# A change to a kernel

A Trainium2 kernel in Tile. Each change is traced through the code before it is run; then its result is given, and at the end why.

## The inputs

From the reference program:

~~~python
kernel_name = 'mk_hybrid_d1_jaxref_r4_5c9068'
~~~

The reference program's inputs, by name, type and shape:

~~~text
L0_attn_a_x: float32 [4, 1024, 256]
L0_attn_a_ln_gamma: float32 [256]
L0_attn_a_ln_beta: float32 [256]
L0_attn_a_w_qkv: float32 [256, 768]
L0_attn_a_b_qkv: float32 [768]
L0_attn_a_w_out: float32 [256, 256]
L0_attn_a_b_out: float32 [256]
L0_attn_b_Wk: float32 [64, 256]
L0_attn_b_Wv: float32 [64, 256]
L0_attn_b_Wq: float32 [64, 256]
L0_attn_b_Wo: float32 [256, 64]
L0_attn_b_ckw: float32 [64, 4]
L0_attn_b_ckb: float32 [64]
L0_attn_b_cvw: float32 [64, 4]
L0_attn_b_cvb: float32 [64]
L0_attn_b_cqw: float32 [64, 4]
L0_attn_b_cqb: float32 [64]
L0_attn_b_mW1: float32 [64, 64]
L0_attn_b_mW2: float32 [64, 64]
L0_attn_b_aW: float32 [64, 256]
L0_attn_b_ab: float32 [64]
L0_attn_b_eW: float32 [64, 256]
L0_attn_b_eb: float32 [64]
L0_attn_b_tW: float32 [64, 256]
L0_attn_b_tb: float32 [64]
L0_attn_b_norm_g: float32 [256]
L0_attn_b_gW: float32 [256, 256]
L0_attn_b_gb: float32 [256]
L0_ffn_weight: float32 [256, 256]
~~~

## The kernel

This version passes the check below. Parts that the changes do not touch are left out, as marked.

~~~python
from collections import deque
from contextlib import ExitStack
import concourse.bass as bass
import concourse.tile as tile
from concourse import mybir
from concourse.masks import make_identity
from concourse._compat import with_exitstack
F32 = mybir.dt.float32
AF = mybir.ActivationFunctionType
ALU = mybir.AluOpType
AX = mybir.AxisListType
PSUM = bass.MemoryType.PSUM
DRAM = bass.MemoryType.DRAM
P = 128
B, S, C = 4, 1024, 256
NT = S // P
H, HD = 16, 16
SL = 32
NG = H // 4
KR = HD + 1
VW = 8 * KR + SL - KR
D = 64
N5 = 512
EPS_LN = 1e-5
BLOCKS = ((0, 512), (512, 256), (768, 256))
@with_exitstack
def tile_hybrid(ctx: ExitStack, tc: tile.TileContext, x, ln_gamma, ln_beta, w_qkv, b_qkv, w_out, b_out,
                Wk, Wv, Wq, Wo, ckw, ckb, cvw, cvb, cqw, cqb, mW1, mW2, aW, ab, eW, eb, tW, tb,
                norm_g, gW, gb, ffn_w, out):
    nc = tc.nc
    V, G, A = nc.vector, nc.gpsimd, nc.scalar
    T = nc.tensor
    keep = ctx.enter_context(tc.tile_pool(name="keep", bufs=1))
    small = ctx.enter_context(tc.tile_pool(name="small", bufs=4))
    drk = ctx.enter_context(tc.tile_pool(name="drk", bufs=1, space=DRAM))
    drp = ctx.enter_context(tc.tile_pool(name="drp", bufs=2, space=DRAM))
    ident = keep.tile([P, P], F32, name="ident")
    make_identity(nc, ident)
    nhalf = keep.tile([P, 8], F32, name="nhalf")
    G.memset(nhalf, -0.5)
    X = keep.tile([P, B, NT, C], F32, name="X")
    ffn = keep.tile([P, 2, C], F32, name="ffn")
    wo = keep.tile([P, 2, C], F32, name="wo")
    dq = [drk.tile([C, S], F32, name=f"dq{b}") for b in range(B)]
    dk = [drk.tile([C, S], F32, name=f"dk{b}") for b in range(B)]
    dv = [drk.tile([2, P, NT, VW], F32, name=f"dv{b}") for b in range(B)]
    dh = [drk.tile([P, 2, B, P], F32, name=f"dh{c}") for c in range(NT)]
    dzer = drk.tile([NG, N5], F32, name="dzer")
    def rsqrt(src, n, scale, eps, name):
        t = small.tile([P, 8], F32, tag="rs_in", name=f"rsi_{name}")
        r = small.tile([P, 8], F32, tag="rs_out", name=f"rso_{name}")
        V.tensor_scalar(t[:, :n], src, float(scale), float(eps), ALU.mult, ALU.add)
        G.tensor_tensor(out=r[:, :n], in0=t[:, :n], in1=nhalf[:, :n], op=ALU.pow)
        return r
    def norm_stats(src, n, name):
        st = small.tile([P, 4, 6], F32, tag="ln_st", name=f"st_{name}")
        mv = small.tile([P, 4, 2], F32, tag="ln_mv", name=f"mv_{name}")
        for i in range(n):
            V.bn_stats(st[:, i, :], src[i])
            V.bn_aggr(mv[:, i, :], st[:, i, :])
        r = rsqrt(mv[:, :n, 1], n, 1.0, EPS_LN, name)
        nb = small.tile([P, 4], F32, tag="ln_nb", name=f"nb_{name}")
        G.tensor_mul(nb[:, :n], mv[:, :n, 0], r[:, :n])
        G.tensor_scalar(nb[:, :n], nb[:, :n], -1.0, None, ALU.mult)
        return r, nb
    def norm_apply(dst, src, rn, n):
        r, nb = rn
        for i in range(n):
            A.activation(dst[i], src[i], AF.Identity, scale=r[:, i : i + 1], bias=nb[:, i : i + 1])
    def row(src):
        return src.rearrange("(o c) -> o c", o=1).partition_broadcast(P)
    def flat(t):
        return t.rearrange("p b t -> p (b t)")
    cst = ctx.enter_context(tc.tile_pool(name="cst2", bufs=1))
    wvk = cst.tile([P, 2, P], F32, name="wvk")
    wqq = cst.tile([P, 2, P], F32, name="wqq")
    wae = cst.tile([P, 2, P], F32, name="wae")
    wt = cst.tile([P, 2, D], F32, name="wt")
    woT = cst.tile([D, C], F32, name="woT")
    gwT = cst.tile([P, 2, C], F32, name="gwT")
    gb_bc = cst.tile([P, C], F32, name="gb_bc")
    cw_vk = cst.tile([P, 5], F32, name="cw_vk")
    cw_qq = cst.tile([P, 5], F32, name="cw_qq")
    b_ae = cst.tile([P, 1], F32, name="b_ae")
    b_t = cst.tile([P, 1], F32, name="b_t")
    off = cst.tile([P, 2], F32, name="off")
    ident4 = cst.tile([P, 4, P], F32, name="ident4")
    oa = cst.tile([D, P], F32, name="oa")
    oe = cst.tile([P, P], F32, name="oe")
    ot = cst.tile([P, 2], F32, name="ot")
    j1 = cst.tile([P, P], F32, name="j1")
    j2 = cst.tile([P, P], F32, name="j2")
    thn = cst.tile([P, NT, B], F32, name="thn")
    fe = cst.tile([P, B, P], F32, name="fe")
    x1 = cst.tile([P, B, P], F32, name="x1")
    stp = ctx.enter_context(tc.tile_pool(name="stp", bufs=2))
    xsp = ctx.enter_context(tc.tile_pool(name="xsp", bufs=1))
    def new_state(c):
        s1 = stp.tile([P, B, 2, D], F32, tag="s1", name=f"s1_{c}")
        s2 = stp.tile([P, B, D], F32, tag="s2", name=f"s2_{c}")
        w2 = stp.tile([D, B, D], F32, tag="w2", name=f"w2_{c}")
        return s1, s2, w2
    state = new_state(0)
    slp = ctx.enter_context(tc.tile_pool(name="slp", bufs=1))
    vp = ctx.enter_context(tc.tile_pool(name="vp", bufs=2))
    ngp = ctx.enter_context(tc.tile_pool(name="ngp", bufs=2))
    ptp = ctx.enter_context(tc.tile_pool(name="ptp", bufs=4))
    epp = ctx.enter_context(tc.tile_pool(name="epp", bufs=1))
    psp = ctx.enter_context(tc.tile_pool(name="psp", bufs=1, space=PSUM))
    ring = ctx.enter_context(tc.tile_pool(name="ring", bufs=7, space=PSUM))
    pools = {"a": ctx.enter_context(tc.tile_pool(name="asp", bufs=8))}
    taken = [0]
    def mps(shape, name):
        taken[0] += 1
        return ring.tile(shape, F32, tag="m", name=name)
    kslots = [slp.tile([P, S], F32, name=f"kslot{i}") for i in range(5)]
    qslots = [slp.tile([P, N5], F32, name=f"qslot{i}") for i in range(3)]
    ngs = [slp.tile([P, SL], F32, name=f"ng{i}") for i in range(2)]
    def extra(t):
        return t.rearrange("(i r) n -> i r n", r=SL)[:, HD, :]
    units = [
        (k, b, tuple(range(g, g + N5 // w)))
        for k, (t0, w) in enumerate(BLOCKS)
        for b in range(B)
        for g in range(0, NG, N5 // w)
    ]
    U = len(units)
    vals, kS, qS, aS = {}, {}, {}, {}
    k_slot = {}
    for u, (k, b, gs) in enumerate(units):
        for e in range(len(gs)):
            k_slot[u, e] = len(k_slot) % len(kslots)
    def load_keys(u, groups):
        if u >= U:
            return
        k, b, gs = units[u]
        for e in groups:
            if e >= len(gs) or (u, e) in kS:
                continue
            kt = kS[u, e] = kslots[k_slot[u, e]]
            for i in range(4):
                h = 4 * gs[e] + i
                nc.sync.dma_start(kt[SL * i : SL * i + HD, :], dk[b][HD * h : HD * h + HD, :])
    def load_queries(u):
        if u >= U or u in qS:
            return
        k, b, gs = units[u]
        t0, w = BLOCKS[k]
        q = qS[u] = qslots[u % 3]
        nc.sync.dma_start(extra(q), dzer)
        for e, g in enumerate(gs):
            for i in range(4):
                h = 4 * g + i
                nc.sync.dma_start(
                    q[SL * i : SL * i + HD, e * w : (e + 1) * w], dq[b][HD * h : HD * h + HD, t0 : t0 + w]
                )
    def load_values(u):
        k, b, gs = units[u]
        if (k, b, gs[0] // 2) not in vals:
            v = vals[k, b, gs[0] // 2] = vp.tile([P, NT, VW], F32, tag="v", name=f"v_{u}")
            nc.sync.dma_start(v, dv[b][gs[0] // 2])
    nms = {}
    def maxima(u, n, pr):
        k, b, gs = units[u]
        j, hf = n // 2, n % 2
        kt = kS[u, j * len(gs) // 4]
        if u not in nms:
            nms[u] = ngp.tile([P, 2, 4, 4], F32, tag="nm", name=f"nm_{u}")
        for e in range(2):
            o = SL * (2 * pr + e)
            ps = mps([P, N5], f"mx_{u}_{n}_{pr}")
            T.matmul(
                ps, lhsT=qS[u][o : o + SL, j * P : (j + 1) * P], rhs=kt[o : o + SL, hf * N5 : (hf + 1) * N5],
                start=True, stop=True,
            )
            V.tensor_reduce(nms[u][:, hf, 2 * pr + e, j : j + 1], ps, AX.X, ALU.max, negate=True)
    def maxima_rows(u):
        ng = ngs[u % 2]
        V.tensor_tensor(
            out=ng[:, 0:16], in0=nms[u][:, 0].rearrange("p i j -> p (i j)"),
            in1=nms[u][:, 1].rearrange("p i j -> p (i j)"), op=ALU.min,
        )
        nt = ngp.tile([P, SL], F32, tag="nt", name=f"nt_{u}")
        V.transpose(nt, ng)
        d = drp.tile([4, SL, SL], F32, tag="d", name=f"d_{u}")
        nc.sync.dma_start(d.rearrange("k c r -> (k c) r"), nt)
        for i in range(4):
            nc.sync.dma_start(
                qS[u][SL * i + HD : SL * i + KR, :].rearrange("o (j k r) -> o j k r", k=4, r=SL),
                d[:, 4 * i : 4 * i + 4, :].rearrange("k j r -> j k r").unsqueeze(0),
            )
    pts = {}
    def scores(u, kc, pr):
        k, b, gs = units[u]
        w = BLOCKS[k][1]
        pt = pts[u, kc, pr] = ptp.tile([P, 2, N5], F32, tag="pt", name=f"pt_{u}_{kc}_{pr}")
        for e in range(2):
            o = SL * (2 * pr + e)
            ps = mps([P, N5], f"sc_{u}_{kc}_{pr}")
            for g in range(len(gs)):
                T.matmul(
                    ps[:, g * w : (g + 1) * w], lhsT=kS[u, g][o : o + SL, kc * P : (kc + 1) * P],
                    rhs=qS[u][o : o + SL, g * w : (g + 1) * w], start=True, stop=True, skip_group_check=True,
                )
            A.activation(pt[:, e, :], ps, AF.Exp, scale=1.0 / HD**0.5)
    avs = {}
    def weigh(u, kc, parts):
        k, b, gs = units[u]
        if kc == 0 and parts[0] == 0:
            avs[u] = psp.tile([P, N5], F32, tag="av", name=f"av_{u}")
        v = vals[k, b, gs[0] // 2]
        w = N5 // 2
        for part in parts:
            for i in range(4):
                o = (4 * (gs[part * len(gs) // 2] % 2) + i) * KR
                T.matmul(
                    avs[u][SL * i : SL * (i + 1), part * w : (part + 1) * w],
                    lhsT=v[:, kc, o : o + SL],
                    rhs=pts[u, kc, i // 2][:, i % 2, part * w : (part + 1) * w],
                    start=kc == 0 and part == 0, stop=kc == NT - 1, skip_group_check=True,
                )
        if kc == NT - 1 and parts[-1] == 1:
            a = pools["a"].tile([P, N5], F32, tag="a", name=f"a_{u}")
            V.tensor_copy(a, avs[u])
            for e, g in enumerate(gs):
                wb = BLOCKS[k][1]
                aS[k, b, g] = a[:, e * wb : (e + 1) * wb]
    xs_of = {}
    def finish(b, t):
# ... lines 230 to 233 left out
        at = epp.tile([P, 2, H, HD], F32, tag="at", name=f"at_{n}")
        for e in ts:
            tp = mps([P, H, SL], f"tp_{n}_{e}")
            for g in range(NG):
                T.transpose(
# ... lines 239 to 241 left out
            rd = small.tile([P, H], F32, tag="rd", name=f"rd_{n}_{e}")
            V.reciprocal(rd, tp[:, :, 0])
            V.tensor_tensor(
                out=at[:, e], in0=tp[:, :, 1:KR], in1=rd.unsqueeze(2).to_broadcast([P, H, HD]), op=ALU.mult
            )
            yield 1
        av = at.rearrange("p e h d -> p e (h d)")
        def turned(src, name):
            ps = mps([P, 2, 2, P], f"{name}p_{n}")
            for e in ts:
                for cc in range(2):
                    T.transpose(ps[:, cc, e, :], src[:, e, cc * P : (cc + 1) * P], ident)
            dst = epp.tile([P, 2, 2, P], F32, tag="tT", name=f"{name}_{n}")
            A.copy(dst, ps)
            return dst
        def times(srcT, w, name):
            ps = mps([P, 2, C], f"{name}_{n}")
            for e in ts:
                for cc in range(2):
                    T.matmul(ps[:, e, :], lhsT=srcT[:, cc, e, :], rhs=w[:, cc, :], start=cc == 0, stop=cc == 1)
            return ps
        def normed(name):
            src = [X[:, b, t + e, :] for e in ts]
            hn = epp.tile([P, 2, C], F32, tag="hn", name=f"{name}_{n}")
            rn = norm_stats(src, 2, f"{name}{n}")
            yield 1
            norm_apply([hn[:, e, :] for e in ts], src, rn, 2)
            return hn
# ... lines 270 to 281 left out
        for e in ts:
            nc.sync.dma_start(dh[t + e][:, :, b, :], hdT[:, :, e, :])
        yield 1
        if k not in xs_of:
            xs_of[k] = xsp.tile([P, BLOCKS[k][1] // P, 2, P], F32, tag="xs", name=f"xs_{k}")
        hf = slice(D * (b // 2), D * (b // 2) + D)
        tps = mps([P, 2, P], f"tps_{n}")
# ... lines 289 to 291 left out
        yield 1
    carry = {}
    lanes = {"finish": [], "memory": [], "outputs": [], "before": []}
    at = {"half": 0}
    def start(lane, gen, key=None):
        lanes[lane].append([gen, at["half"], key])
    def piece(lane):
        w = lanes[lane][0]
        gap = next(w[0], None)
        if gap is None:
            lanes[lane].pop(0)
        else:
            w[1] = at["half"] + gap
    def beside(most):
        at["half"] += 1
        for lane in lanes:
            while lanes[lane] and lanes[lane][0][1] <= at["half"] and most > 0:
                n = taken[0]
                piece(lane)
                most -= taken[0] > n
    def through(lane, first=lambda key: True):
        while lanes[lane] and first(lanes[lane][0][2]):
            piece(lane)
    def theta(k):
        xs = xs_of.pop(k)
        n = BLOCKS[k][1] // P
        for h in range(0, n, 2):
            xh = xs[:, h : h + 2].rearrange("p c b t -> p (c b t)")
            u = pools["wk"].tile([P, N5], F32, tag="w", name=f"u_{k}_{h}")
            V.scalar_tensor_tensor(out=u, in0=xh, scalar=-1.0, in1=xh, op0=ALU.mult, op1=ALU.min)
            A.activation(u, u, AF.Exp)
            w = pools["wk"].tile([P, N5], F32, tag="w", name=f"w_{k}_{h}")
            V.tensor_scalar(w, u, 1.0, None, ALU.add)
            yield 1
            V.scalar_tensor_tensor(out=u, in0=w, scalar=-1.0, in1=u, op0=ALU.add, op1=ALU.subtract)
            A.activation(w, w, AF.Ln)
            G.tensor_sub(w, w, u)
            V.scalar_tensor_tensor(out=w, in0=xh, scalar=0.0, in1=w, op0=ALU.max, op1=ALU.add)
            yield 2
            ps = mps([P, 2, 2, 2], f"thp_{k}_{h}")
            for c in range(2):
                for b in range(2):
                    o = (2 * c + b) * P
                    T.matmul(ps[:, c, :, b], lhsT=w[:, o : o + P], rhs=ot, start=True, stop=True)
            c0 = BLOCKS[k][0] // P + h
            V.tensor_scalar(
                thn[:, c0 : c0 + 2, :], ps.rearrange("p c h b -> p c (h b)"), -0.01, None, ALU.mult
            )
            yield 1
    def load_hid(c):
        t = pools["hid"].tile([P, 2, B, P], F32, tag="hid", name=f"hid_{c}")
        nc.sync.dma_start(t, dh[c])
        return t
    hids = {}
    def chunk(c, box):
        wk, lp = pools["wk"], pools["lp"]
        full = [P, B, P]
        def work(name):
            return wk.tile(full, F32, tag="w", name=f"{name}_{c}")
        def own(name, shape=full, tag=None):
            return lp.tile(shape, F32, tag=tag or name, name=f"{name}_{c}")
        hidT = hids[c]
        def projected(w, name):
            ps = mps(full, f"{name}_{c}")
            for cc in range(2):
                T.matmul(ps, lhsT=w[:, cc, :], rhs=hidT[:, cc], start=cc == 0, stop=cc == 1)
            return ps
        got = {}
        for what, w, cw in (("vk", wvk, cw_vk), ("qq", wqq, cw_qq)):
            ps = projected(w, f"{what}ps")
            r = wk.tile([P, B, P + 3], F32, tag="w", name=f"r{what}_{c}")
            if c == 0:
                G.memset(r[:, :, 0:3], 0.0)
            else:
                G.tensor_copy(r[:, :, 0:3], carry[what])
            A.copy(r[:, :, 3:], ps)
            carry[what] = small.tile([P, B, 3], F32, tag=f"cy{what}", name=f"cy{what}_{c}", bufs=2)
            G.tensor_copy(carry[what], r[:, :, P : P + 3])
            y = got[what] = own(what)
            A.activation(y, r[:, :, 0:P], AF.Identity, scale=cw[:, 0:1], bias=cw[:, 4:5])
            for j in range(1, 4):
                V.scalar_tensor_tensor(
                    out=y, in0=r[:, :, j : j + P], scalar=cw[:, j : j + 1], in1=y, op0=ALU.mult, op1=ALU.add
                )
            yield 1
        vk, qq = got["vk"], got["qq"]
        ps = projected(wae, "aeps")
        sg = work("sg")
        A.activation(sg, ps, AF.Tanh, bias=b_ae, scale=0.5)
        yield 1
        ps = mps(full, f"natp_{c}")
# ... lines 383 to 386 left out
        sq = wk.tile([P, B, D], F32, tag="w", name=f"sqk_{c}")
        G.tensor_mul(sq, nat[:, :, D:], nat[:, :, D:])
        kk = small.tile([P, B], F32, tag="kk", name=f"kk_{c}")
        V.tensor_reduce(kk, sq, AX.X, ALU.add)
        yield 1
        pa = mps(full, f"pa_{c}")
        T.matmul(flat(pa), lhsT=oa, rhs=flat(sg)[:D, :], start=True, stop=True)
        oma = own("oma", tag="m1")
        A.activation(oma, pa, AF.Identity, bias=off[:, 0:1])
        yield 1
        pe = mps(full, f"pe_{c}")
        T.matmul(flat(pe), lhsT=oe[D:, :], rhs=flat(sg)[D:, :], start=True, stop=True)
        eta = own("eta", tag="m2")
        A.activation(eta, pe, AF.Identity, bias=off[:, 1:2])
# ... lines 401 to 404 left out
        def scan(dst, factor, added, r=slice(0, P)):
            V.tensor_tensor_scan(
                out=flat(dst)[r, :], data0=flat(factor)[r, :], data1=flat(added)[r, :], initial=0.0,
                op0=ALU.mult, op1=ALU.add,
            )
# ... lines 410 to 416 left out
        el = small.tile([P, B], F32, tag="el", name=f"el_{c}")
# ... lines 418 to 425 left out
        ps = mps(full, f"kqp_{c}")
# ... lines 427 to 432 left out
        if not last:
            lT = small.tile([P, B], F32, tag="lT", name=f"lT_{c}")
            G.tensor_copy(lT, ls[:, :, P - 1])
            mT = small.tile([P, B], F32, tag="mT", name=f"mT_{c}")
# ... lines 437 to 441 left out
            for name, j, au, xe in (("d1", j1, au1, x1[:, :, P - 1 : P]), ("d2", j2, au2, el.unsqueeze(2))):
                d = own(name)
                t = work(f"{name}t")
                h = slice(0, D) if name == "d1" else slice(D, P)
                G.tensor_mul(d, j.unsqueeze(1).to_broadcast(full), au[:, :, P - 1 : P].to_broadcast(full))
                G.tensor_mul(t[h], ident.unsqueeze(1).to_broadcast(full)[h], xe[h].to_broadcast([D, B, P]))
                G.tensor_add(d[h], d[h], t[h])
                ds.append(d)
            d1, d2 = ds
        yield 1
        s1, s2, w2 = box["state"]
        zT = mps([D, B, P], f"zT_{c}")
        for b in range(B):
            T.matmul(zT[:, b, :], lhsT=s1[D:, b, 0, :], rhs=vk[D:, b, :], start=True, stop=True)
        aT = own("aT", [D, B, P])
        A.activation(aT, zT, AF.Tanh, scale=0.5)
        V.scalar_tensor_tensor(out=aT, in0=aT, scalar=1.0, in1=zT, op0=ALU.add, op1=ALU.mult)
        yield 1
        zn = mps([P, B, D], f"zn_{c}")
        for b in range(B):
            T.matmul(zn[:, b, :], lhsT=vk[D:, b, :], rhs=s1[D:, b, 0, :], start=True, stop=True)
        dra = own("dra", [P, 3, B, D])
        sn = own("sn", [P, B, D])
        A.activation(sn, zn, AF.Tanh, scale=0.5)
        V.scalar_tensor_tensor(out=dra[:, 2], in0=sn, scalar=1.0, in1=zn, op0=ALU.add, op1=ALU.mult)
        t1 = own("t1", [P, B, D])
        V.scalar_tensor_tensor(out=t1, in0=sn, scalar=-1.0, in1=dra[:, 2], op0=ALU.add, op1=ALU.mult)
        V.scalar_tensor_tensor(out=t1, in0=t1, scalar=-0.5, in1=sn, op0=ALU.mult, op1=ALU.add)
        yield 2
        prT = mps([D, B, P], f"prT_{c}")
        for b in range(B):
            T.matmul(prT[:, b, :], lhsT=s2[:D, b, :], rhs=aT[:, b, :], start=True, stop=True)
        rT = own("rT", [D, B, P], tag="sq")
        V.scalar_tensor_tensor(out=rT, in0=prT, scalar=0.5, in1=vk[:D], op0=ALU.mult, op1=ALU.subtract)
        yield 1
        prn = mps([P, B, D], f"prn_{c}")
        for b in range(B):
            T.matmul(prn[:, b, :], lhsT=aT[:, b, :], rhs=s2[:D, b, :], start=True, stop=True)
        V.scalar_tensor_tensor(
            out=dra[:, 1], in0=prn, scalar=0.5, in1=nat[:, :, :D], op0=ALU.mult, op1=ALU.subtract
# ... lines 482 to 484 left out
        for b in range(B):
            T.matmul(da[:, b, :], lhsT=rT[:, b, :], rhs=w2[:, b, :], start=True, stop=True)
        V.scalar_tensor_tensor(out=dra[:, 0], in0=t1, scalar=1.0, in1=da, op0=ALU.add, op1=ALU.mult)
        sq = own("sq", [P, 3, B, D])
        A.activation(sq, dra, AF.Square)
        ss = small.tile([P, 3, B], F32, tag="ss", name=f"ss_{c}")
        V.tensor_reduce(ss, sq, AX.X, ALU.add)
        n2 = small.tile([P, B], F32, tag="n2", name=f"n2_{c}")
# ... lines 493 to 498 left out
        wt_ = small.tile([P, B], F32, tag="wt", name=f"wt_{c}")
        V.scalar_tensor_tensor(out=wt_, in0=n2, scalar=1.0, in1=thn[:, c, :], op0=ALU.min, op1=ALU.mult)
        dzw = own("dzw", [P, B, 2, D])
        wb = wt_.unsqueeze(2).to_broadcast([P, B, D])
# ... lines 503 to 505 left out
        V.tensor_mul(rw, dra[:, 1], wb)
        if not last:
            al = work("al")
            for t, o in ((mT, 0), (lT, D)):
                G.tensor_mul(al[:, :, o : o + D], dra[:, 2], t.unsqueeze(2).to_broadcast([P, B, D]))
        yield 3
        if not last:
            after = new_state(c + 1)
            p2 = mps([P, B, D], f"p2_{c}")
            for b in range(B):
                T.matmul(p2[:, b, :], lhsT=d2[:, b, :], rhs=s2[:, b, :], start=True, stop=False)
                T.matmul(p2[:, b, :], lhsT=al[:, b, :], rhs=rw[:, b, :], start=False, stop=True)
            A.copy(after[1], p2)
            yield 1
            p1 = mps([P, B, D], f"p1_{c}")
            for b in range(B):
                T.matmul(p1[:, b, :], lhsT=d1[:, b, :], rhs=s1[:, b, 0, :], start=True, stop=False)
                T.matmul(p1[:, b, :], lhsT=kl[:, b, :], rhs=dzw[:, b, 0, :], start=False, stop=True)
            V.tensor_copy(after[0][:, :, 0, :], p1)
            A.copy(after[0][:, :, 1, :], p1)
            yield 1
        hp_ = mps(full, f"hp_{c}")
        for b in range(B):
            T.matmul(hp_[:, b, :], lhsT=s1[:, b].rearrange("p e o -> p (e o)"), rhs=qq[:, b, :], start=True, stop=False)
            T.matmul(
                hp_[:, b, :], lhsT=dzw[:, b].rearrange("p e o -> p (e o)"), rhs=kqm[:, b, :], start=False, stop=True
            )
        h = own("h", tag="m1")
        A.activation(h, hp_, AF.Tanh, scale=0.5)
        V.scalar_tensor_tensor(out=h, in0=h, scalar=1.0, in1=hp_, op0=ALU.add, op1=ALU.mult)
        hau = own("hau", tag="m2")
        G.tensor_mul(hau, h, au2)
        if not last:
            pw = mps([D, B, D], f"pw_{c}")
            for b in range(B):
                T.transpose(pw[:, b, :], after[1][:D, b, :], ident[:D, :D])
            A.copy(after[2], pw)
            box["state"] = after
        yield 1
        ah = mps(full, f"ah_{c}")
        for b in range(B):
            T.matmul(ah[:, b, :], lhsT=aT[:, b, :], rhs=h[:D, b, :], start=True, stop=True)
        ahm = work("ahm")
        V.tensor_mul(ahm, ah, ms)
        yield 1
        through("outputs")
        rp = mps([D, B, P], f"rp_{c}")
        for b in range(B):
            T.matmul(rp[:, b, :], lhsT=s2[:, b, :], rhs=hau[:, b, :], start=True, stop=False)
            T.matmul(rp[:, b, :], lhsT=rw[:, b, :], rhs=ahm[:, b, :], start=False, stop=True)
        ret = box["ret", c] = pools["op"].tile([D, B, P], F32, tag="ret", name=f"ret_{c}")
        A.activation(ret, rp, AF.Copy, scale=0.5)
        yield 1
    def output(c, box):
        op = pools["op"]
        ret, hidT = box.pop(("ret", c)), hids.pop(c)
        o2 = op.tile([P, B, C], F32, tag="o2", name=f"o2_{c}")
        gt = op.tile([P, B, C], F32, tag="gt", name=f"gt_{c}")
        ss = small.tile([P, B], F32, tag="oss", name=f"oss_{c}")
        pairs = [slice(0, 2), slice(2, 4)]
        for p in pairs:
            ps = mps([P, 2, C], f"ops_{c}_{p.start}")
            for e in range(2):
                T.matmul(ps[:, e, :], lhsT=ret[:, p.start + e, :], rhs=woT, start=True, stop=True)
            A.copy(o2[:, p, :], ps)
            for b in (p.start, p.start + 1):
                A.activation(gt[:, b, :], o2[:, b, :], AF.Square, accum_out=ss[:, b : b + 1])
            yield 1
        for p in pairs:
            ps = mps([P, 2, C], f"gps_{c}_{p.start}")
            for e in range(2):
                for cc in range(2):
                    T.matmul(
                        ps[:, e, :], lhsT=hidT[:, cc, p.start + e, :], rhs=gwT[:, cc, :], start=cc == 0, stop=cc == 1
                    )
            V.tensor_tensor(
                out=gt[:, p, :], in0=ps, in1=gb_bc.unsqueeze(1).to_broadcast([P, 2, C]), op=ALU.add
            )
            yield 1
        r = rsqrt(ss, B, 1.0 / C, 1e-6, f"o{c}")
        yield 1
        for b in range(B):
            V.scalar_tensor_tensor(
                out=gt[:, b, :], in0=o2[:, b, :], scalar=r[:, b : b + 1], in1=gt[:, b, :], op0=ALU.mult, op1=ALU.mult
            )
        Xc = X[:, :, c, :]
        G.tensor_add(Xc, Xc, gt)
        yield 2
        xb = [X[:, b, c, :] for b in range(B)]
        rn = norm_stats(xb, B, f"e{c}")
        yield 1
        norm_apply([o2[:, b, :] for b in range(B)], xb, rn, B)
        yield 2
        for p in pairs:
            ps = mps([P, 2, 2, P], f"oth_{c}_{p.start}")
            for e in range(2):
                for cc in range(2):
                    T.transpose(ps[:, cc, e, :], o2[:, p.start + e, cc * P : (cc + 1) * P], ident)
            hT = op.tile([P, 2, 2, P], F32, tag="hT", name=f"ohT_{c}_{p.start}")
            A.copy(hT, ps)
            yield 1
            pf = mps([P, 2, C], f"opf_{c}_{p.start}")
            for e in range(2):
                for cc in range(2):
                    T.matmul(pf[:, e, :], lhsT=hT[:, cc, e, :], rhs=ffn[:, cc, :], start=cc == 0, stop=cc == 1)
            V.tensor_add(gt[:, p, :], X[:, p, c, :], pf)
            yield 1
        nc.sync.dma_start(out[:, c * P : (c + 1) * P, :].rearrange("b p c -> p b c"), gt)
    def memory_setup(sp):
        def transposed(dst, src, rows, name):
            for cc in range(2):
                ps = mps([P, P], f"{name}{cc}")
                T.transpose(ps[:, :rows], src[:rows, cc * P : (cc + 1) * P], ident[:rows, :rows])
                V.tensor_copy(dst[:, cc, :], ps[:, :rows])
        with nc.allow_non_contiguous_dma(reason="small constants"):
# ... lines 621 to 630 left out
            ng_bc = sp.tile([P, C], F32, name="ng_bc")
# ... lines 632 to 635 left out
        for n, (dst, lo, hi) in enumerate(((wvk, Wv, Wk), (wqq, Wq, Wq), (wae, aW, eW))):
            t = sp.tile([P, C], F32, tag="nat", name=f"nat{n}")
# ... lines 638 to 641 left out
        tn = sp.tile([D, C], F32, tag="nat", name="tn")
# ... lines 643 to 645 left out
        wn = sp.tile([P, 2, D], F32, name="wn")
        nc.sync.dma_start(wn, Wo.rearrange("(oc p) i -> p oc i", p=P))
        gn = sp.tile([P, 2, C], F32, name="gn")
# ... lines 649 to 677 left out
        m1 = sp.tile([D, P], F32, name="m1")
        m2 = sp.tile([D, P], F32, name="m2")
# ... lines 680 to 696 left out
    with tc.manual_schedule(engines={mybir.EngineType.PE}):
        with ExitStack() as s1_:
            cst1 = s1_.enter_context(tc.tile_pool(name="cst1", bufs=1))
            wg = cst1.tile([P, 2, 3 * C], F32, name="wg")
            bqk = cst1.tile([P, 4], F32, name="bqk")
            bo = cst1.tile([P, C], F32, name="bo")
            lnp = s1_.enter_context(tc.tile_pool(name="lnp", bufs=2))
            hTp = s1_.enter_context(tc.tile_pool(name="hTp", bufs=1))
            cmp_ = s1_.enter_context(tc.tile_pool(name="cmp", bufs=4))
            vtp = s1_.enter_context(tc.tile_pool(name="vtp", bufs=1))
            xts = {}
            def load_x(b, hf):
                t = lnp.tile([P, 4, C], F32, tag="x", name=f"x_{b}_{hf}")
                nc.sync.dma_start(t, x[b, hf * N5 : (hf + 1) * N5, :].rearrange("(n p) c -> p n c", p=P))
                xts[b, hf] = t
            load_x(0, 0)
            load_x(0, 1)
            onz = lnp.tile([NG, S], F32, tag="h", name="onz")
            zer = lnp.tile([NG, N5], F32, tag="h", name="zer")
# ... lines 716 to 725 left out
            with tc.tile_pool(name="set", bufs=1) as sp:
                raw = sp.tile([P, 2, 3 * C], F32, name="raw")
                A.dma_start(raw, w_qkv.rearrange("(cc p) n -> p cc n", p=P))
                fw = sp.tile([P, 2, C], F32, name="fw")
                gam = sp.tile([P, 2], F32, name="gam")
                bet = sp.tile([P, 2], F32, name="bet")
                bqr = sp.tile([P, 4], F32, name="bqr")
                bvT = sp.tile([P, 2], F32, name="bvT")
                bor = sp.tile([P, C], F32, name="bor")
# ... lines 735 to 753 left out
                bvb = sp.tile([P, 2, P], F32, name="bvb")
# ... lines 755 to 759 left out
                ones = sp.tile([P, P], F32, name="ones")
                G.memset(ones, 1.0)
                asum = sp.tile([P, 1], F32, name="asum")
# ... lines 763 to 765 left out
                sc = sp.tile([P, 3], F32, name="sc")
# ... lines 767 to 769 left out
                pos = sp.tile([P, 2, C], F32, name="pos")
# ... lines 771 to 778 left out
            vtile = vtp.tile([P, 2, NT, VW], F32, name="vtile")
# ... lines 780 to 783 left out
            def project(b):
                hT = hTp.tile([P, 2, S], F32, tag="hT", name=f"hT_{b}")
                for hf in range(2):
# ... lines 787 to 789 left out
                    h = lnp.tile([P, 4, C], F32, tag="h", name=f"h_{b}_{hf}")
                    st = small.tile([P, 4, 6], F32, tag="ln_st", name=f"st_a{b}{hf}")
                    mv = small.tile([P, 4, 2], F32, tag="ln_mv", name=f"mv_a{b}{hf}")
                    r = small.tile([P, 6, 4], F32, tag="rr", name=f"rr_a{b}{hf}")
# ... lines 794 to 823 left out
                for n in (0, 2, 1, 3):
                    dst = (dq if n < 2 else dk)[b][(n % 2) * P : (n % 2) * P + P, :]
                    for hf in range(2):
# ... lines 827 to 832 left out
                        c = cmp_.tile([P, N5], F32, tag="c", name=f"c_{b}_{n}_{hf}")
# ... lines 834 to 857 left out
            def ended(u):
                k, b, gs = units[u]
                def tile_of(t):
                    yield from finish(b, t)
                    left[k] -= 2
                    if left[k] == 0:
                        yield from theta(k)
                        left[k] = None
                if gs[-1] == NG - 1:
                    t0, w = BLOCKS[k]
                    for t in range(t0 // P, (t0 + w) // P, 2):
                        start("finish", tile_of(t), u)
            def room_for(u):
                if u >= 8:
                    last = max(v for v in range(U) if units[v][:2] == units[u - 8][:2])
                    through("finish", lambda key: key <= last)
            todo = deque((u, n) for u in range(U) for n in range(NT))
            MOST = ((1, 0), (3, 0))
            LEAD = 3
            def half(u, kc, pr):
                pend = None
                if u is not None:
                    scores(u, kc, pr)
                if todo:
                    mu, n = todo[0]
                    maxima(mu, n, 1 - pr)
                    if pr == 1:
                        todo.popleft()
                        if n == NT - 1:
                            pend = mu
                if pend is not None:
                    maxima_rows(pend)
            late = None
            def unit(u):
                nonlocal late
                for kc in range(NT):
                    if kc == 0:
                        load_keys(u + 1, range(1, 4))
                    if kc == 3:
                        if u + 2 < U and units[u + 2][0] == 0 and units[u + 2][1] != units[u + 1][1]:
                            through("before", lambda key: key == "batch")
                        load_queries(u + 2)
                        load_keys(u + 2, (0,))
                        if u + 1 < U:
                            load_values(u + 1)
                    for pr in range(2):
                        half(u, kc, pr)
                        if late is not None and pr == 1:
                            weigh(*late, (0, 1))
                            if late[1] == NT - 1:
                                ended(late[0])
                        yield pr
                    late = (u, kc)
                    if kc == NT - 2:
                        room_for(u)
            box = {"state": state}
            def memory():
                for k, (t0, w) in enumerate(BLOCKS):
                    while left[k] is not None:
                        yield 1
                    c0, c1 = t0 // P, (t0 + w) // P
                    hids[c0] = load_hid(c0)
                    for c in range(c0, c1):
                        yield from chunk(c, box)
                        start("outputs", output(c, box))
                        if c + 1 < c1:
                            hids[c + 1] = load_hid(c + 1)
                            yield 1
            n0 = sum(1 for k, _, _ in units if k == 0)
            with ExitStack() as ph:
                sp2 = ph.enter_context(tc.tile_pool(name="set2", bufs=1))
                for u in range(2):
                    load_queries(u)
                    load_keys(u, (0,))
                load_values(0)
                start("before", project(1), "batch")
                for _ in range(NT + LEAD):
                    for pr in range(2):
                        half(None, None, pr)
                        beside(1)
                for u in range(n0):
                    b = units[u][1]
                    if units[u][2][0] == 0 and 0 < b < B - 1:
                        start("before", project(b + 1), "batch")
                    if u == 2:
                        start("before", memory_setup(sp2))
                    for pr in unit(u):
                        beside(MOST[0][pr])
                through("before")
        with ExitStack() as ph:
            pools["wk"] = ph.enter_context(tc.tile_pool(name="wk", bufs=3))
            pools["lp"] = ph.enter_context(tc.tile_pool(name="lp", bufs=1))
            pools["op"] = ph.enter_context(tc.tile_pool(name="op", bufs=1))
            pools["hid"] = ph.enter_context(tc.tile_pool(name="hidp", bufs=2))
            start("memory", memory())
            for u in range(n0, U):
                for pr in unit(u):
                    beside(MOST[1][pr])
            weigh(*late, (0, 1))
            ended(late[0])
            while any(lanes.values()):
                beside(3)
_A = ['x', 'ln_gamma', 'ln_beta', 'w_qkv', 'b_qkv', 'w_out', 'b_out']
_B = ['Wk', 'Wv', 'Wq', 'Wo', 'ckw', 'ckb', 'cvw', 'cvb', 'cqw', 'cqb', 'mW1', 'mW2', 'aW', 'ab', 'eW', 'eb', 'tW', 'tb',
      'norm_g', 'gW', 'gb']
_INS = [f'L0_attn_a_{n}' for n in _A] + [f'L0_attn_b_{n}' for n in _B] + ['L0_ffn_weight']
_OUTS = [((B, S, C), 'float32')]
def kernel(**inputs):
# ... lines 966 to 972 left out
    for name in _INS:
        a = _np.ascontiguousarray(inputs[name])
        arrays[f"in_{name}_dram"] = a
        args.append(nc.dram_tensor(f"in_{name}_dram", a.shape, _mybir.dt.from_np(a.dtype), kind="ExternalInput").ap())
    for i, (shape, dtype) in enumerate(_OUTS):
        dt = _mybir.dt.from_np(_np.dtype(dtype))
        args.append(nc.dram_tensor(f"out_{i}_dram", shape, dt, kind="ExternalOutput").ap())
# ... lines 980 to 985 left out
~~~

## The check

Each version is built for the chip and then run in the instruction-level simulator with its race detector on. The run must end, and the outputs must be finite and agree with the reference within bounds. A version can fail by a data race, a semaphore race, a deadlock, NaN or inf, wrong values, a read of memory that it has not written, or a refusal by the build. The simulator fills memory that was never written with NaN and refuses most reads of bytes that still belong to an earlier tile. Tile gives a tile its slot at its first write; tiles of one tag take their slots in the order in which the code first writes them, while other ready work may be reordered; a deadlock over slots is found when the kernel is built.

## Change 1, to the kernel above

~~~diff
--- before.py
+++ after.py
@@ -22,7 +22,7 @@
 D = 64
 N5 = 512
 EPS_LN = 1e-5
-BLOCKS = ((0, 512), (512, 256), (768, 256))
+BLOCKS = ((0, 256), (256, 256), (512, 256), (768, 256))
 @with_exitstack
 def tile_hybrid(ctx: ExitStack, tc: tile.TileContext, x, ln_gamma, ln_beta, w_qkv, b_qkv, w_out, b_out,
                 Wk, Wv, Wq, Wo, ckw, ckb, cvw, cvb, cqw, cqb, mW1, mW2, aW, ab, eW, eb, tW, tb,
@@ -193,16 +193,19 @@
     def scores(u, kc, pr):
         k, b, gs = units[u]
         w = BLOCKS[k][1]
+        ps = [mps([P, N5], f"sc_{u}_{kc}_{pr}") for e in range(2)]
+        for g in range(len(gs)):
+            for e in range(2):
+                o = SL * (2 * pr + e)
+                T.matmul(
+                    ps[e][:, g * w : (g + 1) * w], lhsT=kS[u, g][o : o + SL, kc * P : (kc + 1) * P],
+                    rhs=qS[u][o : o + SL, g * w : (g + 1) * w], start=True, stop=True, skip_group_check=True,
+                )
+            if g + 1 < len(gs):
+                yield
         pt = pts[u, kc, pr] = ptp.tile([P, 2, N5], F32, tag="pt", name=f"pt_{u}_{kc}_{pr}")
         for e in range(2):
-            o = SL * (2 * pr + e)
-            ps = mps([P, N5], f"sc_{u}_{kc}_{pr}")
-            for g in range(len(gs)):
-                T.matmul(
-                    ps[:, g * w : (g + 1) * w], lhsT=kS[u, g][o : o + SL, kc * P : (kc + 1) * P],
-                    rhs=qS[u][o : o + SL, g * w : (g + 1) * w], start=True, stop=True, skip_group_check=True,
-                )
-            A.activation(pt[:, e, :], ps, AF.Exp, scale=1.0 / HD**0.5)
+            A.activation(pt[:, e, :], ps[e], AF.Exp, scale=1.0 / HD**0.5)
     avs = {}
     def weigh(u, kc, parts):
         k, b, gs = units[u]
@@ -244,7 +247,7 @@
             V.tensor_tensor(
                 out=at[:, e], in0=tp[:, :, 1:KR], in1=rd.unsqueeze(2).to_broadcast([P, H, HD]), op=ALU.mult
             )
-            yield 1
+            yield e
         av = at.rearrange("p e h d -> p e (h d)")
         def turned(src, name):
             ps = mps([P, 2, 2, P], f"{name}p_{n}")
@@ -282,6 +285,7 @@
         for e in ts:
             nc.sync.dma_start(dh[t + e][:, :, b, :], hdT[:, :, e, :])
         yield 1
+        through("before", lambda key: key <= 2)
         if k not in xs_of:
             xs_of[k] = xsp.tile([P, BLOCKS[k][1] // P, 2, P], F32, tag="xs", name=f"xs_{k}")
         hf = slice(D * (b // 2), D * (b // 2) + D)
@@ -292,23 +296,29 @@
         yield 1
     carry = {}
     lanes = {"finish": [], "memory": [], "outputs": [], "before": []}
-    at = {"half": 0}
+    at = {"now": 0.0, "gap": 1.0}
     def start(lane, gen, key=None):
-        lanes[lane].append([gen, at["half"], key])
+        lanes[lane].append([gen, at["now"], key])
     def piece(lane):
         w = lanes[lane][0]
+        n = taken[0]
         gap = next(w[0], None)
+        used = taken[0] > n
+        at["now"] += 0.4 * used
         if gap is None:
             lanes[lane].pop(0)
         else:
-            w[1] = at["half"] + gap
+            w[1] = at["now"] + gap * at["gap"]
+        return used
     def beside(most):
-        at["half"] += 1
         for lane in lanes:
-            while lanes[lane] and lanes[lane][0][1] <= at["half"] and most > 0:
-                n = taken[0]
-                piece(lane)
-                most -= taken[0] > n
+            while lanes[lane] and lanes[lane][0][1] <= at["now"] and most > 0:
+                most -= piece(lane)
+    def alone():
+        while any(lanes.values()):
+            due = [(w[0][1], lane) for lane, w in lanes.items() if w]
+            at["now"] = max(at["now"], min(due)[0])
+            piece(next(lane for t, lane in due if t <= at["now"]))
     def through(lane, first=lambda key: True):
         while lanes[lane] and first(lanes[lane][0][2]):
             piece(lane)
@@ -339,9 +349,10 @@
             )
             yield 1
     def load_hid(c):
-        t = pools["hid"].tile([P, 2, B, P], F32, tag="hid", name=f"hid_{c}")
+        while c - 2 in hids:
+            piece("outputs")
+        t = hids[c] = pools["hid"].tile([P, 2, B, P], F32, tag="hid", name=f"hid_{c}")
         nc.sync.dma_start(t, dh[c])
-        return t
     hids = {}
     def chunk(c, box):
         wk, lp = pools["wk"], pools["lp"]
@@ -373,7 +384,7 @@
                 V.scalar_tensor_tensor(
                     out=y, in0=r[:, :, j : j + P], scalar=cw[:, j : j + 1], in1=y, op0=ALU.mult, op1=ALU.add
                 )
-            yield 1
+            yield 0
         vk, qq = got["vk"], got["qq"]
         ps = projected(wae, "aeps")
         sg = work("sg")
@@ -388,12 +399,12 @@
         G.tensor_mul(sq, nat[:, :, D:], nat[:, :, D:])
         kk = small.tile([P, B], F32, tag="kk", name=f"kk_{c}")
         V.tensor_reduce(kk, sq, AX.X, ALU.add)
-        yield 1
+        yield 0
         pa = mps(full, f"pa_{c}")
         T.matmul(flat(pa), lhsT=oa, rhs=flat(sg)[:D, :], start=True, stop=True)
         oma = own("oma", tag="m1")
         A.activation(oma, pa, AF.Identity, bias=off[:, 0:1])
-        yield 1
+        yield 0
         pe = mps(full, f"pe_{c}")
         T.matmul(flat(pe), lhsT=oe[D:, :], rhs=flat(sg)[D:, :], start=True, stop=True)
         eta = own("eta", tag="m2")
@@ -448,7 +459,7 @@
                 G.tensor_add(d[h], d[h], t[h])
                 ds.append(d)
             d1, d2 = ds
-        yield 1
+        yield 0
         s1, s2, w2 = box["state"]
         zT = mps([D, B, P], f"zT_{c}")
         for b in range(B):
@@ -456,7 +467,7 @@
         aT = own("aT", [D, B, P])
         A.activation(aT, zT, AF.Tanh, scale=0.5)
         V.scalar_tensor_tensor(out=aT, in0=aT, scalar=1.0, in1=zT, op0=ALU.add, op1=ALU.mult)
-        yield 1
+        yield 0
         zn = mps([P, B, D], f"zn_{c}")
         for b in range(B):
             T.matmul(zn[:, b, :], lhsT=vk[D:, b, :], rhs=s1[D:, b, 0, :], start=True, stop=True)
@@ -467,13 +478,13 @@
         t1 = own("t1", [P, B, D])
         V.scalar_tensor_tensor(out=t1, in0=sn, scalar=-1.0, in1=dra[:, 2], op0=ALU.add, op1=ALU.mult)
         V.scalar_tensor_tensor(out=t1, in0=t1, scalar=-0.5, in1=sn, op0=ALU.mult, op1=ALU.add)
-        yield 2
+        yield 1
         prT = mps([D, B, P], f"prT_{c}")
         for b in range(B):
             T.matmul(prT[:, b, :], lhsT=s2[:D, b, :], rhs=aT[:, b, :], start=True, stop=True)
         rT = own("rT", [D, B, P], tag="sq")
         V.scalar_tensor_tensor(out=rT, in0=prT, scalar=0.5, in1=vk[:D], op0=ALU.mult, op1=ALU.subtract)
-        yield 1
+        yield 0
         prn = mps([P, B, D], f"prn_{c}")
         for b in range(B):
             T.matmul(prn[:, b, :], lhsT=aT[:, b, :], rhs=s2[:D, b, :], start=True, stop=True)
@@ -508,7 +519,7 @@
             al = work("al")
             for t, o in ((mT, 0), (lT, D)):
                 G.tensor_mul(al[:, :, o : o + D], dra[:, 2], t.unsqueeze(2).to_broadcast([P, B, D]))
-        yield 3
+        yield 2
         if not last:
             after = new_state(c + 1)
             p2 = mps([P, B, D], f"p2_{c}")
@@ -516,14 +527,14 @@
                 T.matmul(p2[:, b, :], lhsT=d2[:, b, :], rhs=s2[:, b, :], start=True, stop=False)
                 T.matmul(p2[:, b, :], lhsT=al[:, b, :], rhs=rw[:, b, :], start=False, stop=True)
             A.copy(after[1], p2)
-            yield 1
+            yield 0
             p1 = mps([P, B, D], f"p1_{c}")
             for b in range(B):
                 T.matmul(p1[:, b, :], lhsT=d1[:, b, :], rhs=s1[:, b, 0, :], start=True, stop=False)
                 T.matmul(p1[:, b, :], lhsT=kl[:, b, :], rhs=dzw[:, b, 0, :], start=False, stop=True)
             V.tensor_copy(after[0][:, :, 0, :], p1)
             A.copy(after[0][:, :, 1, :], p1)
-            yield 1
+            yield 0
         hp_ = mps(full, f"hp_{c}")
         for b in range(B):
             T.matmul(hp_[:, b, :], lhsT=s1[:, b].rearrange("p e o -> p (e o)"), rhs=qq[:, b, :], start=True, stop=False)
@@ -548,17 +559,18 @@
         ahm = work("ahm")
         V.tensor_mul(ahm, ah, ms)
         yield 1
-        through("outputs")
+        while ("ret", c - 1) in box:
+            piece("outputs")
         rp = mps([D, B, P], f"rp_{c}")
         for b in range(B):
             T.matmul(rp[:, b, :], lhsT=s2[:, b, :], rhs=hau[:, b, :], start=True, stop=False)
             T.matmul(rp[:, b, :], lhsT=rw[:, b, :], rhs=ahm[:, b, :], start=False, stop=True)
         ret = box["ret", c] = pools["op"].tile([D, B, P], F32, tag="ret", name=f"ret_{c}")
         A.activation(ret, rp, AF.Copy, scale=0.5)
-        yield 1
+        yield 0
     def output(c, box):
         op = pools["op"]
-        ret, hidT = box.pop(("ret", c)), hids.pop(c)
+        ret, hidT = box["ret", c], hids[c]
         o2 = op.tile([P, B, C], F32, tag="o2", name=f"o2_{c}")
         gt = op.tile([P, B, C], F32, tag="gt", name=f"gt_{c}")
         ss = small.tile([P, B], F32, tag="oss", name=f"oss_{c}")
@@ -570,7 +582,9 @@
             A.copy(o2[:, p, :], ps)
             for b in (p.start, p.start + 1):
                 A.activation(gt[:, b, :], o2[:, b, :], AF.Square, accum_out=ss[:, b : b + 1])
-            yield 1
+            if p is pairs[1]:
+                box.pop(("ret", c))
+            yield 0
         for p in pairs:
             ps = mps([P, 2, C], f"gps_{c}_{p.start}")
             for e in range(2):
@@ -581,7 +595,9 @@
             V.tensor_tensor(
                 out=gt[:, p, :], in0=ps, in1=gb_bc.unsqueeze(1).to_broadcast([P, 2, C]), op=ALU.add
             )
-            yield 1
+            if p is pairs[1]:
+                hids.pop(c)
+            yield 0
         r = rsqrt(ss, B, 1.0 / C, 1e-6, f"o{c}")
         yield 1
         for b in range(B):
@@ -872,12 +888,13 @@
                     last = max(v for v in range(U) if units[v][:2] == units[u - 8][:2])
                     through("finish", lambda key: key <= last)
             todo = deque((u, n) for u in range(U) for n in range(NT))
-            MOST = ((1, 0), (3, 0))
+            MOST = ((2,0),(3,0))
+            GAP2 = 1.0
             LEAD = 3
             def half(u, kc, pr):
                 pend = None
-                if u is not None:
-                    scores(u, kc, pr)
+                parts = iter(()) if u is None else scores(u, kc, pr)
+                next(parts, None)
                 if todo:
                     mu, n = todo[0]
                     maxima(mu, n, 1 - pr)
@@ -885,17 +902,21 @@
                         todo.popleft()
                         if n == NT - 1:
                             pend = mu
+                for _ in parts:
+                    pass
                 if pend is not None:
                     maxima_rows(pend)
+                at["now"] += 0.5
             late = None
+            n0 = sum(1 for k, _, _ in units if k == 0)
             def unit(u):
                 nonlocal late
                 for kc in range(NT):
                     if kc == 0:
                         load_keys(u + 1, range(1, 4))
                     if kc == 3:
-                        if u + 2 < U and units[u + 2][0] == 0 and units[u + 2][1] != units[u + 1][1]:
-                            through("before", lambda key: key == "batch")
+                        if u + 2 < n0:
+                            through("before", lambda key: key <= units[u + 2][1])
                         load_queries(u + 2)
                         load_keys(u + 2, (0,))
                         if u + 1 < U:
@@ -904,6 +925,7 @@
                         half(u, kc, pr)
                         if late is not None and pr == 1:
                             weigh(*late, (0, 1))
+                            at["now"] += 0.4
                             if late[1] == NT - 1:
                                 ended(late[0])
                         yield pr
@@ -916,31 +938,28 @@
                     while left[k] is not None:
                         yield 1
                     c0, c1 = t0 // P, (t0 + w) // P
-                    hids[c0] = load_hid(c0)
+                    load_hid(c0)
                     for c in range(c0, c1):
                         yield from chunk(c, box)
                         start("outputs", output(c, box))
                         if c + 1 < c1:
-                            hids[c + 1] = load_hid(c + 1)
+                            load_hid(c + 1)
                             yield 1
-            n0 = sum(1 for k, _, _ in units if k == 0)
             with ExitStack() as ph:
                 sp2 = ph.enter_context(tc.tile_pool(name="set2", bufs=1))
                 for u in range(2):
                     load_queries(u)
-                    load_keys(u, (0,))
+                    load_keys(u, range(2 - u))
                 load_values(0)
-                start("before", project(1), "batch")
+                for b in range(1, B):
+                    start("before", project(b), b)
+                    if b == 2:
+                        start("before", memory_setup(sp2), b)
                 for _ in range(NT + LEAD):
                     for pr in range(2):
                         half(None, None, pr)
                         beside(1)
                 for u in range(n0):
-                    b = units[u][1]
-                    if units[u][2][0] == 0 and 0 < b < B - 1:
-                        start("before", project(b + 1), "batch")
-                    if u == 2:
-                        start("before", memory_setup(sp2))
                     for pr in unit(u):
                         beside(MOST[0][pr])
                 through("before")
@@ -955,8 +974,8 @@
                     beside(MOST[1][pr])
             weigh(*late, (0, 1))
             ended(late[0])
-            while any(lanes.values()):
-                beside(3)
+            at["gap"] = GAP2
+            alone()
 _A = ['x', 'ln_gamma', 'ln_beta', 'w_qkv', 'b_qkv', 'w_out', 'b_out']
 _B = ['Wk', 'Wv', 'Wq', 'Wo', 'ckw', 'ckb', 'cvw', 'cvb', 'cqw', 'cqb', 'mW1', 'mW2', 'aW', 'ab', 'eW', 'eb', 'tW', 'tb',
       'norm_g', 'gW', 'gb']
~~~

### Trace

1. Hunks in order.
- BLOCKS becomes four blocks of 256 columns.
- `scores` becomes a generator: two ring tiles held, matmuls group-major, one `yield` between groups.
- `finish`: `yield e`, and `through("before", key <= 2)` ahead of `xs`/`tps`.
- The clock `at` becomes a float; `piece` returns `used`; `alone` is new.
- `load_hid` writes `hids` itself and drives "outputs" while `c - 2 in hids`.
- Chunk gaps shrink; `through("outputs")` becomes a loop on `("ret", c-1) in box`.
- `output` pops `ret` and `hids` after their last readers.
- `half`, `unit` and `memory` follow; `n0` moves up.
- The prologue loads keys with `range(2 - u)` and queues the projects of b = 1 to 3 with key b; `memory_setup` gets key 2. The tail calls `alone()`.

2. Units. Each (k, b) gives gs (0,1) and (2,3): 4·4·2 = 32, so U stays 32 and n0 falls from 16 to 8. `k_slot[u,e] = (2u+e) % 5`. Is a key slot overwritten while scores still need it? In unit u, kc 0 loads entry 2u+3 over entry 2u-2, which is (u-1, 0); kc 3 loads 2u+4 over 2u-1, which is (u-1, 1). All of unit u-1's scores and maxima are already issued, and these are tiles, so Tile orders the DMA after the readers. Queries: slot (u+2)%3 equals (u-1)%3, also finished.

3. Are keys present at each maxima? The prologue takes 11 steps: unit 0 n 0..7, unit 1 n 0..2. `kS[u, j*len(gs)//4]` with length 2 gives e=0 for n 0..3 and e=1 for n 4..7. Unit 0 therefore needs (0,1) at step 4, and `load_keys(0, range(2))` supplies it; unit 1 needs only (1,0). In unit 0, kc 0 handles (1, n=3) with e=0 and kc 1 handles n=4 with e=1, loaded at kc 0. A middle unit: at kc 5 maxima starts unit u+2 n=0, whose (u+2,0) and queries came at kc 3. Every key is loaded before its read.

4. DRAM sources. Unit 0 kc 3 loads unit 2 (b=1) after `through(key <= 1)`. Unit 2 loads unit 4 (b=2) after keys ≤ 2, which include `memory_setup`. Unit 4 loads unit 6 (b=3) after key 3. From unit 6 on, `u + 2 < n0` is false and all projects are done. All keys in the lane are integers, so the comparison never meets None.

5. `scores`. PE order is sc0/g0, sc1/g0, mx0, mx1, sc0/g1, sc1/g1. Can seven ring slots deadlock? First writes follow the tile order, and four tiles at most are open inside a half; earlier halves are completely emitted, with their readers. The exp waits for a `pt` slot: (u,kc,pr) reuses (u,kc-2,pr), whose `weigh` was issued at kc-1, pr 1. No cycle. The second group has `start=True` in the same bank: the Trainium skill's PSUM page says that clears bits and not data, and group 0 needs no further accumulation. Row tiles: e=0, e=1 and maxima's opposite `pr` use four different row groups, but each has its own bank; within one sc bank both matmuls use the same rows. The PSUM collision rule for different row tiles is respected.

6. `weigh` and values. `gs[part*2//2] % 2` gives 0, then 1; the o offsets cover both halves of the value tile. `start` only at kc 0 part 0 clears the bank's quadrant, and part 1 overwrites where its bits are clear. Two `v` buffers: v for u+1 is loaded at kc 3 of unit u, after weigh(u-1, 7) at kc 0.

7. `a` tiles: eight slots. a_u is written in unit u+1 kc 0, and `room_for(u)` at kc 6 of unit u drains finishes up to the last unit of (k,b) of u-8. Each (k,b) has two units and one finish of two row tiles, keyed by the second unit. For u=8 last=1; for u=31 last=23. The needed readers are emitted first.

8. Does anything touch `pools["wk"]` before it exists? `theta(0)` needs b=3's finish, started by `ended(7)` in unit 8 kc 0, which is phase two. `finish` may start in phase one at unit 2; it reads `wt`-type constants around `tps`, and the new `through` finishes `memory_setup` first. The setup of `left` is in left-out lines, as is part of `finish`; nothing is guessed there. `xs` has one buffer, but the finish lane is FIFO with theta(k) before block k+1's finishes.

9. Lane loops. `next` returning 0 is not None, so `yield 0` does not pop a lane. `beside` no longer advances time, but every `half` adds 0.5. In `alone`, now is at least the minimum due, so `next(lane ...)` always finds one; memory's `yield 1` wait moves its due time past now and lets finish run. Can a generator re-enter itself? Finish drives "before", memory drives "outputs"; no printed line goes the other way.

10. `ret` with one buffer: chunk c drives outputs until output(c-1) pops `ret` after both ops pairs, so every reader precedes ret_c's write. `output(c-1)` is in the lane because `start` follows its chunk. For c=0 the key is absent. `hid` with two buffers: load_hid(c) waits for c-2's pop, after both gps pairs, the last reader. At block borders, for example c0=2, output(0) is either finished or queued. `o2` and `gt` stay sequential through the FIFO lane.

11. Slots held across yields. `rs_out` has four: a paused finish holds one; one memory piece can force output(c-2)'s rsqrt and norm_stats, and output(c-1) may then add one. That is four, with finish due again after 1.0. Could `wk` (three) jam between theta's u, w and a running chunk? About three pieces per kc put two chunks well inside the eight units before the next theta: memory of block 0 runs roughly units 10 to 15, theta(1) about unit 17. The estimate is rough, since some pieces are hidden, and leaves a small residual risk of a slot deadlock.

12. Space and names: `xs` shrinks from 4 KiB to 2 KiB per partition, no other tile grows. `at` inside `finish` is local; elsewhere only its items are assigned. `n0` is bound before `unit` runs.

13. Weighing. The riskiest new access is ret_c and hid_c reusing slots while older outputs are pending; the two `while` loops with pops after the last matmuls close it. Next is the held score pair across maxima, closed by four of seven slots. Only the timing-dependent `wk`/`small` occupancy stays unproved, with no concrete cycle found. A pass is forecast.

Verdict before the run: it passes the check (chance of passing: 82 in 100).

### Result

The version passed the check.

## Why change 1 passed

A near version read memory that it had not written, or went out of bounds:

~~~text
RuntimeError: Attempt to read data for sbuf tensor wt_102 (id: 14) accessed memory that's uninitialized
~~~

From that version to this one:

~~~diff
--- before.py
+++ after.py
@@ -194,14 +194,17 @@
         k, b, gs = units[u]
         w = BLOCKS[k][1]
+        ps = [mps([P, N5], f"sc_{u}_{kc}_{pr}") for e in range(2)]
+        for g in range(len(gs)):
+            for e in range(2):
+                o = SL * (2 * pr + e)
+                T.matmul(
+                    ps[e][:, g * w : (g + 1) * w], lhsT=kS[u, g][o : o + SL, kc * P : (kc + 1) * P],
+                    rhs=qS[u][o : o + SL, g * w : (g + 1) * w], start=True, stop=True, skip_group_check=True,
+                )
+            if g + 1 < len(gs):
+                yield
         pt = pts[u, kc, pr] = ptp.tile([P, 2, N5], F32, tag="pt", name=f"pt_{u}_{kc}_{pr}")
         for e in range(2):
-            o = SL * (2 * pr + e)
-            ps = mps([P, N5], f"sc_{u}_{kc}_{pr}")
-            for g in range(len(gs)):
-                T.matmul(
-                    ps[:, g * w : (g + 1) * w], lhsT=kS[u, g][o : o + SL, kc * P : (kc + 1) * P],
-                    rhs=qS[u][o : o + SL, g * w : (g + 1) * w], start=True, stop=True, skip_group_check=True,
-                )
-            A.activation(pt[:, e, :], ps, AF.Exp, scale=1.0 / HD**0.5)
+            A.activation(pt[:, e, :], ps[e], AF.Exp, scale=1.0 / HD**0.5)
     avs = {}
     def weigh(u, kc, parts):
@@ -283,4 +286,5 @@
             nc.sync.dma_start(dh[t + e][:, :, b, :], hdT[:, :, e, :])
         yield 1
+        through("before", lambda key: key <= 2)
         if k not in xs_of:
             xs_of[k] = xsp.tile([P, BLOCKS[k][1] // P, 2, P], F32, tag="xs", name=f"xs_{k}")
@@ -890,6 +894,6 @@
             def half(u, kc, pr):
                 pend = None
-                if u is not None:
-                    scores(u, kc, pr)
+                parts = iter(()) if u is None else scores(u, kc, pr)
+                next(parts, None)
                 if todo:
                     mu, n = todo[0]
@@ -899,4 +903,6 @@
                         if n == NT - 1:
                             pend = mu
+                for _ in parts:
+                    pass
                 if pend is not None:
                     maxima_rows(pend)
@@ -948,5 +954,6 @@
                 for b in range(1, B):
                     start("before", project(b), b)
-                start("before", memory_setup(sp2), B)
+                    if b == 2:
+                        start("before", memory_setup(sp2), b)
                 for _ in range(NT + LEAD):
                     for pr in range(2):
~~~

The easiest place to break was the first use of the constants that `memory_setup` fills. `finish` multiplies by one of them, `wt`, just after the line that makes the `tps` tile; those matmul lines are left out, so the reader is inferred from `tps`, `xs` and the message's `wt_102`.

With 256-column blocks a finish of block 0 starts after two units: `ended(1)` runs in unit 2, kc 0. `memory_setup` may then still be an unfinished generator in the "before" lane, advanced only when `beside` has budget or a `through` on that lane reaches its key. The near version queued it after every `project`, with key `B`, and nothing in `finish` waited for it. Its run stopped on a read of `wt_102` that was uninitialized: the reading code was emitted before the code that writes `wt`, so Tile had no write to order it behind.

Two changes remove that. `start("before", memory_setup(sp2), b)` under `if b == 2` puts the setup ahead of `project(3)`, and `through("before", lambda key: key <= 2)` in `finish` emits it completely before the `tps` tile. The rule comes from the message together with the emission order in the code: a tile's writer must be emitted before its reader.

In the kernel before the change, block 0 took 16 units with four units per batch, and the setup was started at `u == 2`, before the first finish.

On a chip. No chip run of this version is shown, and a pass in the simulator leaves that open.

The trace in hindsight. The forecast was right. Step 8 decided it: it names "`wt`-type constants around `tps`" and the `through` that "finishes `memory_setup` first". It rested partly on left-out lines of `finish` and `memory_setup`.

Step 13 ranks another place, "ret_c and hid_c reusing slots", as riskiest; the near run shows the constants were the exposed read.

Step 11's `wk` and `small` estimate was a guess. The pass settles that no slot deadlock exists in this build.

To carry over. When a change makes a lane of lazily emitted code start sooner, check that every constant it reads is written by code already emitted at that point, or forced out by a drain such as `through`.
